# A change to a kernel

A Trainium2 kernel in raw Bass for eight cores. Each change is traced through the code before it is run; then its result is given, and at the end why.

## The inputs

From the reference program:

~~~python
kernel_name = 'mk_vit_tower_d1_tok_img4096_r4_a9e5e8'
~~~

The reference program's inputs, by name, type and shape, before any split over the cores:

~~~text
x: float32 [32, 64, 64, 2]
L0_tok_A_abslog: float32 [64, 64]
L0_tok_A_phase: float32 [64, 64]
L0_attn_Wq: float32 [1024, 4096]
L0_attn_Wk: float32 [1024, 1024]
L0_attn_Wv: float32 [1024, 1024]
L0_attn_Wo: float32 [4096, 1024]
L0_ffn_gate_w: float32 [8, 1024]
L0_ffn_base_w: float32 [1024, 1024]
L0_ffn_base_b: float32 [1024]
L0_ffn_lora_A: float32 [8, 16, 1024]
L0_ffn_lora_B: float32 [8, 1024, 16]
~~~

## The kernel

This version passes the check below. Parts that the changes do not touch are left out, as marked.

~~~python
from contextlib import ExitStack
import numpy as np
import concourse.bass as bass
from concourse import mybir
F32 = mybir.dt.float32
F16 = mybir.dt.float16
BF16 = mybir.dt.bfloat16
ALU = mybir.AluOpType
ACT = mybir.ActivationFunctionType
X = mybir.AxisListType.X
CORES = 8
P = 128
BATCH, POS, NST = 32, 64, 64
SEQS = BATCH // CORES
HID = 1024
HALF = HID // 2
TOK = SEQS * POS
TILES = TOK // P
KC = HID // P
HEADS, KVH, DH = 32, 8, 128
GRP = HEADS // KVH
H2 = GRP // 2
QW, KVW = GRP * DH, 2 * DH
GW = QW + KVW
STEPS = KVH * TILES
NE, RANK = 8, 16
ER = NE * RANK
AGW = ER + NE
PARTS = (F16, BF16)
# ... lines 30 to 32 left out
BIG = 1e30
COARSE = 16
FINE = HID // COARSE
HH = P // NST
HJ = POS // HH
CHUNK = 8
CHUNKS = HJ // CHUNK
MC = COARSE + 1
MAGIC = 12582912.0
PI = float(np.pi)
# ... lines 43 to 56 stand in the diff
WO_RING = 6
WO_LAG = 4
WO_EARLY = 3
def wo_slot(m):
    return m % WO_EARLY if m < 3 * WO_EARLY else m % (2 * WO_EARLY)
# ... lines 62 to 64 left out
WO_TAIL = {(0, "kvB"): [(0, 0), (0, 1)], (0, "t"): [(1, 0)], (0, "pt"): [(1, 1)], (0, "s"): [(2, 0), (2, 1)],
           (1, "v"): [(3, 0)], (1, "pt"): [(3, 1)]}
# ... lines 67 to 69 left out
def constants():
    p = np.arange(P)
    pos = p % POS
    inv = (1.0 / (np.float32(10000.0) ** (2.0 * np.arange(DH // 2, dtype=np.float32) / np.float32(DH)))).astype(np.float32)
    fr = pos[:, None].astype(np.float32) * inv[None, :]
    causal = pos[:, None] >= np.arange(POS)[None, :]
    s, t = p[:, None], p[None, :]
    mid = POS // 2 - 1
    cum = ((s % POS <= t % POS) * 1.0 - (s % POS <= mid) * 1.0) * (s // POS == t // POS) / 16.0
    mult = [FINE * a for a in range(COARSE)] + [1] + list(range(FINE))
    return {
        "ident": np.eye(P, dtype=np.float32),
        "rope": (np.sqrt(SCORE) * np.concatenate([np.cos(fr), np.sin(fr), -np.sin(fr)], axis=1)).astype(np.float32),
        "masks": np.concatenate([np.where(causal, 0.0, -BIG), (pos[:, None] <= np.arange(POS)[None, :]) * 1.0], axis=1).astype(np.float32),
        "cum": cum.astype(np.float32),
        "mult": np.broadcast_to(np.array(mult, np.float32), (P, len(mult))).copy(),
        "before": np.broadcast_to((np.arange(NE)[None, :] < np.arange(NE)[:, None]).astype(np.float32).reshape(1, NE * NE), (P, NE * NE)).copy(),
# ... lines 87 to 89 left out
class Region:
    def __init__(self, tensor, words):
        self.tensor, self.words, self.used = tensor, words, 0
    def take(self, *shape, dt=F32):
        n = int(np.prod(shape))
        w = n if dt == F32 else n // 2
        assert self.used + w <= self.words, (self.used, w, self.words)
        flat = self.tensor[:, self.used:self.used + w]
        self.used += w
        if dt != F32:
            flat = flat.bitcast(dt)
        names = "abcde"[:len(shape)]
        return flat.rearrange(f"p ({' '.join(names)}) -> p {' '.join(names)}", **dict(zip(names, shape)))
def positive(eng, sem, value):
    if value > 0:
        eng.wait_ge(sem, value)
def tokens_stage(nc, io, m):
    sem = m.sem
    params_in, mult_in, c_in = sem("params_in"), sem("mult_in"), sem("c_in")
    dec_arg, coarse_turns, fine_turns, mags, dec_done, coarse_trig, fine_trig = (sem("t_" + n) for n in
        ("dec_arg", "coarse_turns", "fine_turns", "mags", "dec_done", "coarse_trig", "fine_trig"))
    link, coeffs, coarse_done, fine_re, fine_im, g_pool, g_re, g_im = (sem("t_" + n) for n in
        ("link", "coeffs", "coarse_done", "fine_re", "fine_im", "g_pool", "g_re", "g_im"))
    h_done = sem("h_done")
    m.h_copied = [sem(f"h_copied{hh}") for hh in range(HH)]
    A = Region(m.work, m.work_words)
    params, cs = A.take(2, HJ), A.take(2, HJ, SEQS)
    mult = A.take(MC + FINE)
    u, small = A.take(HJ), A.take(11, HJ)
    t1, c1, d1, s1 = (A.take(HJ, MC) for _ in range(4))
    pre, pim = (A.take(HJ, COARSE) for _ in range(2))
    t2, c2, d2, s2 = (A.take(HJ, FINE) for _ in range(4))
    prod, cf = A.take(2, HJ, SEQS), A.take(2, HJ, SEQS)
    B = Region(m.base, m.base_words)
    gre, gim = (B.take(HJ, SEQS, COARSE) for _ in range(2))
    q1, q2, q3, q4 = (B.take(CHUNK, SEQS, COARSE) for _ in range(4))
    own = lambda hh: slice(hh * NST, (hh + 1) * NST)
    pH = [[m.bank[CHUNKS * hh + q][own(hh)].rearrange("p (j c a) -> p j c a", j=CHUNK, c=SEQS) for q in range(CHUNKS)] for hh in range(HH)]
    chunk = lambda q: slice(q * CHUNK, (q + 1) * CHUNK)
    mf = mult[:, MC:MC + FINE].unsqueeze(1).broadcast_to([P, CHUNK, FINE])
    mc = mult[:, 0:MC].unsqueeze(1).broadcast_to([P, HJ, MC])
    la, ph = params[:, 0, :], params[:, 1, :]
    by_fine = lambda x, q: x[:, chunk(q)].unsqueeze(2).broadcast_to([P, CHUNK, FINE])
    by_coarse = lambda x: x.unsqueeze(2).broadcast_to([P, HJ, MC])
# ... lines 134 to 137 left out
    def sync(sp):
        sp.dma_start(params.rearrange("p a j -> p (a j)"), io["params"]).then_inc(params_in, 16)
        sp.dma_start(cs.rearrange("p r j c -> p (r j c)"), io["x"]).then_inc(c_in, 16)
# ... lines 141 to 160 left out
    def tensor(pe):
        for q in range(CHUNKS):
# ... lines 163 to 166 left out
            for jj in range(CHUNK):
                j = q * CHUNK + jj
                for i, (w, e) in enumerate(((gre, c2), (gim, s2))):
                    for hh in range(HH):
                        last = nc.tensor.matmul(pH[hh][q][:, jj].rearrange("p c a -> p (c a)"), e[own(hh), j, :],
                                                w[own(hh), j].rearrange("p c a -> p (c a)"), start=(i == 0), stop=(i == 1),
                                                skip_group_check=True)
# ... lines 174 to 197 left out
    def copy(act, q, hh):
        act.wait_ge(h_done, q + 1)
        dst, src = copied(q, hh)
        nc.scalar.activation(dst, src, ACT.Copy).then_inc(m.h_copied[hh], 1)
    def copy_dve(dve, q, hh):
        dve.wait_ge(h_done, q + 1)
        dst, src = copied(q, hh)
        nc.vector.tensor_copy(dst, src).then_inc(m.h_copied[hh], 1)
    def vector(dve):
        v = nc.vector
        count = [0]
# ... lines 209 to 214 left out
        def reduced(t, k, angle, by, signal):
# ... lines 216 to 218 left out
            v.scalar_tensor_tensor(f(t), f(k), MAGIC, f(t), ALU.subtract, ALU.subtract).then_inc(signal, 1)
# ... lines 220 to 225 left out
        def factor(q):
# ... lines 227 to 229 left out
            v.tensor_tensor(gre[:, chunk(q)], q1, q2, ALU.subtract).then_inc(g_re, 1)
# ... lines 231 to 233 left out
            v.scalar_tensor_tensor(f(gim[:, chunk(q)]), f(q3), -1.0, f(q4), ALU.mult, ALU.subtract).then_inc(g_im, 1)
# ... lines 235 to 267 left out
        v.tensor_tensor(cf[:, 0], cf[:, 0], prod[:, 0], ALU.subtract).then_inc(link, 1)
        count[0] += 1
        v.tensor_tensor(cf[:, 1], cf[:, 1], prod[:, 1], ALU.add).then_inc(coeffs, 1)
# ... lines 271 to 281 left out
def norm_stage(nc, io, m):
    sem = m.sem
    rows_done, stats, var_ready, sd_ready, rs_ready, shift_ready, x_t, x_hi, x_lo = (sem("n_" + n) for n in
        ("rows_done", "stats", "var_ready", "sd_ready", "rs_ready", "shift_ready", "x_t", "x_hi", "x_lo"))
    xn_ready = [sem(f"n_xn_ready{t}") for t in range(TILES)]
    kept_rows = [sem(f"kept{t}") for t in range(TILES)]
# ... lines 288 to 291 left out
    xn = B.take(TILES, HID)
# ... lines 293 to 295 left out
    R = [m.bank[4 + i] for i in range(4)]
    pX = [[m.bank[2 * t + j][:].rearrange("p (c n) -> p c n", c=4) for j in range(2)] for t in range(TILES)]
    half = lambda j: slice(j * HALF, (j + 1) * HALF)
    def rows(pe):
        for hh in range(HH):
            pe.wait_ge(m.h_copied[hh], CHUNKS)
        for a in range(COARSE):
            last = nc.tensor.transpose(R[a // TURNS][:, (a % TURNS) * P:(a % TURNS + 1) * P], m.hT[:, a, :], m.ident[:])
            if a % TURNS == TURNS - 1:
                last.then_inc(rows_done, 1)
# ... lines 306 to 309 left out
    def keep(act, t, i):
        act.wait_ge(rows_done, i + 1)
        dst, src = kept(t, i)
        nc.scalar.activation(dst, src, ACT.Copy).then_inc(kept_rows[t], 1)
# ... lines 314 to 327 left out
    def normalise(dve):
# ... lines 329 to 334 left out
        for j in range(2):
            v.tensor_scalar(xn[:, 0, half(j)], m.ht[:, 0, half(j)], mv[:, 0, 0:1], rs[:, 0, :], ALU.subtract, ALU.mult).then_inc(xn_ready[0], 1)
# ... lines 337 to 340 left out
    def transposes(pe):
        for j in range(2):
            for t in range(TILES):
                pe.wait_ge(xn_ready[t], j + 1)
                for c in range(4 * j, 4 * j + 4):
                    last = nc.tensor.transpose(pX[t][j][:, c % 4, :], xn[:, t, c * P:(c + 1) * P], m.ident[:])
# ... lines 347 to 351 left out
    def high(act, j):
        for t in range(TILES):
            act.wait_ge(x_t, TILES * j + t + 1)
            nc.scalar.activation(columns(m.xh, t, j), features(t, j), ACT.Copy).then_inc(x_hi, 1)
    def low(dve, j):
        for t in range(TILES):
            dve.wait_ge(x_hi, TILES * j + t + 1)
            nc.vector.tensor_tensor(columns(m.xl, t, j), features(t, j), columns(m.xh, t, j), ALU.subtract).then_inc(x_lo, 1)
    return dict(rows=rows, keep=keep, moments=moments, variances=variances, root=root,
                normalise=normalise, normalise_act=normalise_act, transposes=transposes,
                high=high, low=low)
# ... lines 363 to 369 stand in the diff
        if piece[0] == "w":
            _, g, i = piece
            dst = [m.Wg[g % 2][x][:, 2 * i:2 * i + 2, :].rearrange("p k n -> p (k n)") for x in range(2)]
            src = io["wqkv"][g, :, 2 * i * GW:(2 * i + 2) * GW]
        elif piece[0] == "base":
            c = piece[1]
            dst, src = [m.BT[x][:, c, :] for x in range(2)], io["base"][c]
        elif piece == "ag":
            dst, src = [m.AG[x].rearrange("p k n -> p (k n)") for x in range(2)], io["ag"]
        else:
# ... lines 380 to 387 stand in the diff
        eng.dma_start(staged, src).then_inc(w_in[k % STAGE], 16)
    def high(act, k):
        staged, dst, _ = parts(k)
        act.wait_ge(w_in[k % STAGE], 16 * (k // STAGE + 1))
        if PIECES[k][0] == "w":
            positive(act, m.q_done, (PIECES[k][1] - 1) * TILES)
        nc.scalar.activation(dst[0], staged, ACT.Copy).then_inc(w_high, 1)
# ... lines 395 to 405 stand in the diff
    sem = m.sem
    wo_in = [sem(f"wo_in{i}") for i in range(2 * WO_EARLY)]
    wo_high, wo_low = sem("wo_high"), sem("wo_low")
    m.wo_used = sem("wo_used")
    N = 2 * HID
    D = Region(m.work, m.work_words)
    m.late = D.take(WO_EARLY, N)
    m.late_words = D.used
    early = Region(m.stage, STAGE * SLOT).take(WO_EARLY, N)
# ... lines 415 to 417 left out
    m.WoS = [[halves[i // per].take(N, dt=dt) for dt in PARTS] for i in range(WO_RING)]
    def low_done(eng, x):
        eng.wait_ge(wo_low, x + 1)
    def load(eng, x):
        slot, before = wo_slot(x), wo_before(x)
        if before is not None:
            low_done(eng, before)
        elif slot < WO_EARLY:
            m.weights_split(eng, len(PIECES))
        else:
            eng.wait_ge(m.o_copied, STEPS)
        turn = sum(wo_slot(y) == slot for y in range(x))
        eng.dma_start(slots[slot].rearrange("p (i n) -> p i n", i=2), io["wo"][x]).then_inc(wo_in[slot], 16)
    def high(act, x):
        slot = wo_slot(x)
        act.wait_ge(wo_in[slot], 16 * sum(wo_slot(y) == slot for y in range(x + 1)))
        if x < WO_RING:
            act.wait_ge(m.q_done, STEPS - TILES if x < per else STEPS)
        else:
            act.wait_ge(m.wo_used, x - WO_RING + 1)
        nc.scalar.activation(m.WoS[x % WO_RING][0], slots[slot], ACT.Copy).then_inc(wo_high, 1)
    def low(dve, x):
        slot, part = wo_slot(x), m.WoS[x % WO_RING]
        dve.wait_ge(wo_high, x + 1)
        nc.vector.tensor_tensor(part[1], slots[slot], part[0], ALU.subtract).then_inc(wo_low, 1)
    return dict(load=load, high=high, low=low, low_done=low_done)
def attention_stage(nc, io, m):
    sem, bank = m.sem, m.bank
    ident, rope, masks, cum, xh, xl = m.ident, m.rope, m.masks, m.cum, m.xh, m.xl
    W = Region(m.work, m.work_words)
    KV = W.take(2, TILES, KVW)
    K, V = KV[:, :, :, 0:DH], KV[:, :, :, DH:KVW]
    kx, gate, Ek, eGn = (W.take(TILES, DH) for _ in range(4))
    eG, KR, KD = (W.take(2, TILES, DH) for _ in range(3))
    kt1, kt2 = (W.take(TILES, 2, DH // 2) for _ in range(2))
    qnb, qsum, qrs = (W.take(2, GRP) for _ in range(3))
    knb, ksum, krs = (W.take(TILES) for _ in range(3))
# ... lines 455 to 469 stand in the diff
    kv_done, kv_copied, q_done = sem("kv_done"), sem("kv_copied"), sem("q_done")
    qmax_ready, q_read, qexp_done, q_roped, qrs_ready, q_decayed = (sem(n) for n in
        ("qmax_ready", "q_read", "qexp_done", "q_roped", "qrs_ready", "q_decayed"))
    kmax_ready, kexp_done, k_terms, k_roped, krs_ready, k_decayed = (sem(n) for n in
# ... lines 474 to 487 stand in the diff
            for name, lag in (odd if n % 2 else even):
                if lag is None:
                    if n // TILES < KVH:
                        fns[name](n // TILES)
                elif 0 <= n - lag < STEPS:
                    fns[name](n - lag, (n - lag) % 2)
                beside(n, name)
    def constants_low(pool):
        pool.wait_ge(m.ident_in, 16)
        nc.gpsimd.tensor_copy(m.identb[:], ident[:]).then_inc(mask_ready, 1)
        pool.wait_ge(m.consts_in, 48)
        nc.gpsimd.tensor_copy(m.maskb[:], masks[:, 0, :]).then_inc(mask_ready, 1)
    def tensor(pe, beside):
        mm = nc.tensor.matmul
        def project(out, g, t, cols, chunks):
            tok = slice(t * P, (t + 1) * P)
            for c in chunks:
                wv = [m.Wg[g % 2][i][:, c, cols] for i in range(2)]
                mm(out, xh[:, c, tok], wv[0], start=(c == 0), stop=False, skip_group_check=True)
# ... lines 507 to 527 stand in the diff
            pe.wait_ge(q_decayed, n + 1)
            pe.wait_ge(k_roped, g + 1)
# ... lines 530 to 536 stand in the diff
            for h in range(GRP):
                nc.tensor.transpose(TQ[:, h, :], QR[:, p, h, :], ident[:])
            for h in range(GRP):
                last = nc.tensor.transpose(TE[:, h, :], QD[:, p, h, :], ident[:])
            last.then_inc(t_done, 1)
        def q(n, p, chunks):
            return project(QP[p][:], n // TILES, n % TILES, slice(0, QW), chunks)
        def q_first(n, p):
            if n >= 2:
                pe.wait_ge(q_read, n - 1)
                pe.wait_ge(qexp_done, n - 1)
            q(n, p, range(KC // 2))
        def q_fifth(n, p):
            q(n, p, [KC // 2])
        def q_sixth(n, p):
            q(n, p, [KC // 2 + 1])
        def q_last(n, p):
            q(n, p, range(KC - 2, KC)).then_inc(q_done, 1)
        def cumulate(g):
            pe.wait_ge(gate_ready, g + 1)
            positive(pe, eG_done, g)
            positive(pe, kt_copied, TILES * g)
            mm(G.rearrange("p t d -> p (t d)"), cum[:], gate[:].rearrange("p t d -> p (t d)"), start=True, stop=True,
               skip_group_check=True).then_inc(G_done, 1)
        def scores(n, p):
            if n == 0:
                pe.wait_ge(mask_ready, 2)
# ... lines 564 to 576 stand in the diff
            last.then_inc(sc_done, 1)
# ... lines 578 to 584 stand in the diff
            positive(pe, o_copied, n)
            for b in range(2):
# ... lines 587 to 595 stand in the diff
        def q_exp(n, p):
            act.wait_ge(q_done, n + 1)
            act.wait_ge(qmax_ready, n + 1)
            positive(act, q_decayed, n - 1)
            for h in range(GRP):
                last = a(E[:, p, h, :], QP[p][:, h * DH:(h + 1) * DH], ACT.Exp, bias=qnb[:, p, h:h + 1],
                         accum_out=qsum[:, p, h:h + 1])
            last.then_inc(qexp_done, 1)
        def s_exp(n, p):
            act.wait_ge(smax_ready, n + 1)
            positive(act, p_ready, n - 1)
            for j in range(4):
                last = a(Es[:, p, j, :], SC[:, j, :], ACT.Exp, bias=snb[:, p, j:j + 1], accum_out=ssum[:, p, j:j + 1])
            last.then_inc(sexp_done, 1)
        def kv_copy(g):
            act.wait_ge(kv_done, TILES * (g + 1))
# ... lines 612 to 615 left out
            a(KV[:, g % 2], KVP, ACT.Copy).then_inc(kv_copied, 1)
        def gates(g):
            act.wait_ge(kv_copied, g + 1)
            positive(act, gate_ready, g)
# ... lines 620 to 624 left out
        def k_exp(g):
            act.wait_ge(kmax_ready, g + 1)
            positive(act, k_decayed, g)
            for t in range(TILES):
                last = a(Ek[:, t, :], K[:, g % 2, t, :], ACT.Exp, bias=knb[:, t:t + 1], accum_out=ksum[:, t:t + 1])
            last.then_inc(kexp_done, 1)
# ... lines 631 to 640 stand in the diff
            positive(act, q_decayed, TILES * (g - 1))
            positive(act, k_decayed, g)
            a(eG[:, g % 2], G, ACT.Exp)
            a(eGn, G, ACT.Exp, scale=-1.0).then_inc(eG_done, 1)
        def o_copy(n, p):
            act.wait_ge(o_done, 2 * (n + 1))
            g, t = n // TILES, n % TILES
            for b in range(2):
# ... lines 649 to 656 stand in the diff
        def rope_tab(table, dims):
            for _ in range(len(dims) - len(table.shape)):
                table = table.unsqueeze(1)
            return table.broadcast_to(dims)
        cos, sines = rope[:, 0, :], rope[:, 1:3, :]
        def q_max(n, p):
            dve.wait_ge(q_done, n + 1)
            positive(dve, qexp_done, n - 1)
            v.tensor_reduce(qnb[:, p, :], QP[p][:].rearrange("p (h d) -> p h d", h=GRP), X, ALU.max, negate=True).then_inc(qmax_ready, 1)
        def q_rope(n, p):
            q4 = QP[p][:].rearrange("p (h x d) -> p h x d", h=GRP, x=2)
            dims = [P, GRP, 2, DH // 2]
            dve.wait_ge(qexp_done, n + 1)
            positive(dve, q_roped, n)
            v.tensor_tensor(t1[:], q4, rope_tab(cos, dims), ALU.mult)
            v.tensor_tensor(t2[:, :, ::-1, :], q4, rope_tab(sines, dims), ALU.mult).then_inc(q_read, 1)
            dve.wait_ge(q_read, n + 1)
            positive(dve, t_done, n - 1)
            v.tensor_tensor(QR[:, p].rearrange("p h d -> p (h d)"), t1[:].rearrange("p h x d -> p (h x d)"),
                            t2[:].rearrange("p h x d -> p (h x d)"), ALU.add).then_inc(q_roped, 1)
        def q_decay(n, p):
            g, t = n // TILES, n % TILES
            dve.wait_ge(qexp_done, n + 1)
            dve.wait_ge(eG_done, g + 1)
            v.reciprocal(qrs[:, p, :], qsum[:, p, :]).then_inc(qrs_ready, 1)
            dve.wait_ge(qrs_ready, n + 1)
            positive(dve, t_done, n - 1)
# ... lines 684 to 693 stand in the diff
            dve.wait_ge(sexp_done, n + 1)
            v.reciprocal(srs[:, p, :], ssum[:, p, :]).then_inc(srs_ready, 1)
            dve.wait_ge(srs_ready, n + 1)
            positive(dve, pt_done, n - 1)
            v.tensor_tensor(PR[:, p], Es[:, p], srs[:, p, :].unsqueeze(2).broadcast_to([P, 4, POS]), ALU.mult).then_inc(p_ready, 1)
        def k_rope(g):
# ... lines 700 to 702 left out
            dve.wait_ge(kv_copied, g + 1)
            positive(dve, kexp_done, g)
            v.tensor_reduce(knb, Kg, X, ALU.max, negate=True).then_inc(kmax_ready, 1)
            positive(dve, k_roped, g)
            v.tensor_tensor(kt1[:], k4, rope_tab(cos, dims), ALU.mult)
            v.tensor_tensor(kt2[:, :, ::-1, :], k4, rope_tab(sines, dims), ALU.mult).then_inc(k_terms, 1)
            dve.wait_ge(k_terms, g + 1)
            positive(dve, t_done, TILES * (g - 1))
            v.tensor_tensor(KR[:, g % 2].rearrange("p t d -> p (t d)"), kt1[:].rearrange("p t x d -> p (t x d)"),
                            kt2[:].rearrange("p t x d -> p (t x d)"), ALU.add).then_inc(k_roped, 1)
# ... lines 713 to 725 stand in the diff
            v.reciprocal(krs, ksum).then_inc(krs_ready, 1)
            dve.wait_ge(krs_ready, g + 1)
            positive(dve, t_done, TILES * (g - 1))
# ... lines 729 to 743 stand in the diff
    D = Region(m.work, m.work_words)
    D.used = m.late_words
    xn, lw = D.take(TILES, HID), D.take(TILES, NE, RANK)
    x2h, x2l = D.take(TILES, KC, P, dt=F16), D.take(TILES, KC, P, dt=F16)
    lwh, lwl = D.take(TILES, P, dt=F16), D.take(TILES, P, dt=F16)
    st, mv, sd, rs = D.take(TILES, 2, 6), D.take(TILES, 2), D.take(TILES, 1), D.take(TILES, 1)
    carry = D.take(1)
    lg, ew, sel, rank, wf = (D.take(TILES, NE) for _ in range(5))
    gt, eq = D.take(TILES, NE, NE), D.take(TILES, NE, NE)
    top, ntop, wsum, wr = (D.take(TILES, 1) for _ in range(4))
    Y = [[bank[0], bank[1]], [bank[3], bank[2]]]
    XT = [bank[i][:].rearrange("p (c n) -> p c n", c=4) for i in (5, 6)]
    F = [[bank[7], bank[4]], [bank[3], bank[2]]]
    LG, LWT = bank[0], bank[1]
    y_done = [sem(f"y_done{t}") for t in range(TILES)]
    h2_ready, stats, var_ready, sd_ready, rs_ready, xn_ready, hb_ready = (sem("o_" + n) for n in
        ("h2_ready", "stats", "var_ready", "sd_ready", "rs_ready", "xn_ready", "hb_ready"))
    x_t, x_hi, x_lo, lg_done, top_ready, ew_ready, lw_ready, lw_t, lw_hi, lw_lo, f_done, fin_ready, out_done = (sem("o_" + n) for n in
        ("x_t", "x_hi", "x_lo", "lg_done", "top_ready", "ew_ready", "lw_ready", "lw_t", "lw_hi", "lw_lo", "f_done", "fin_ready", "out_done"))
    link, link2 = sem("o_link"), sem("o_link2")
    cols = lambda y: slice(y * HALF, (y + 1) * HALF)
    def project(pe, t, x, ys=(0, 1)):
        for y in ys:
            if x == 0:
                if t == 0:
                    pe.wait_ge(m.q_read, STEPS - 1 + y)
# ... lines 770 to 776 stand in the diff
            for i in range(2):
                head = 2 * x + i
                for part in range(2):
                    w = m.WoS[x % WO_RING][part][:, i * HID + y * HALF:i * HID + (y + 1) * HALF]
                    last = nc.tensor.matmul(Y[t][y][:], m.oT[:, t, head, :], w, start=(head == 0 and part == 0),
# ... lines 782 to 786 left out
    def x_transpose(pe, t):
        pe.wait_ge(xn_ready, t + 1)
        if t == 0:
            pe.wait_ge(m.pt_copied, STEPS)
            pe.wait_ge(m.kt_copied, STEPS)
        positive(pe, x_lo, t)
        for c in range(KC):
            last = nc.tensor.transpose(XT[c // 4][:, c % 4, :], xn[:, t, c * P:(c + 1) * P], m.ident[:])
        last.then_inc(x_t, 1)
    def gates(pe, t):
# ... lines 797 to 803 stand in the diff
            last = nc.tensor.matmul(LG[:, 0:AGW], x2l[:, t, c, :], m.AG[0][:, c, :], start=False, stop=(c == KC - 1))
        last.then_inc(lg_done, 1)
    def base(pe, t, y):
        mm = nc.tensor.matmul
        if t == 0:
            pe.wait_ge(m.o_copied, STEPS)
            m.weights_split(pe, len(PIECES))
        for c in range(KC):
            mm(F[t][y][:], x2h[:, t, c, :], m.BT[0][:, c, cols(y)], start=(c == 0), stop=False)
            mm(F[t][y][:], x2h[:, t, c, :], m.BT[1][:, c, cols(y)], start=False, stop=False)
            mm(F[t][y][:], x2l[:, t, c, :], m.BT[0][:, c, cols(y)], start=False, stop=False)
    def lw_transpose(pe, t):
        pe.wait_ge(lw_ready, t + 1)
        positive(pe, lw_lo, t)
        nc.tensor.transpose(LWT[:, 0:P], lw[:, t].rearrange("p e r -> p (e r)"), m.ident[:]).then_inc(lw_t, 1)
    def lora(pe, t):
        pe.wait_ge(lw_lo, t + 1)
        for y in range(2):
            for i, (w, x) in enumerate(((lwh, 0), (lwh, 1), (lwl, 0))):
# ... lines 823 to 827 left out
    def high(act, t):
        act.wait_ge(x_t, t + 1)
        for j in range(2):
            nc.scalar.activation(x2h[:, t, 4 * j:4 * j + 4, :], XT[j], ACT.Copy).then_inc(x_hi, 1)
# ... lines 832 to 834 left out
    def lw_high(act, t):
        act.wait_ge(lw_t, t + 1)
        nc.scalar.activation(lwh[:, t, :], LWT[:, 0:P], ACT.Copy).then_inc(lw_hi, 1)
    v = nc.vector
    def residual(dve, t):
        dve.wait_ge(y_done[t], 1)
        for y in range(2):
            hs = m.ht[:, t, cols(y)]
            v.tensor_tensor(hs, Y[t][y][:], hs, ALU.add).then_inc(h2_ready if y else stats, 1)
# ... lines 844 to 850 left out
    def normalise(dve, t):
# ... lines 852 to 855 left out
        v.tensor_scalar(xn[:, t, :], m.ht[:, t, :], mv[:, t, 0:1], rs[:, t, :], ALU.subtract, ALU.mult).then_inc(xn_ready, 1)
    def add_bias(pool, t):
        pool.wait_ge(xn_ready, t + 1)
        nc.gpsimd.tensor_tensor(m.ht[:, t, :], m.ht[:, t, :], m.bias[:], ALU.add).then_inc(hb_ready, 1)
    def low(dve, t):
        for j in range(2):
            dve.wait_ge(x_hi, 2 * t + j + 1)
            last = v.tensor_tensor(x2l[:, t, 4 * j:4 * j + 4, :], XT[j], x2h[:, t, 4 * j:4 * j + 4, :], ALU.subtract)
        last.then_inc(x_lo, 1)
    def gating(dve, t):
        dve.wait_ge(lg_done, t + 1)
        count = [6 * t]
        def step(ins):
            count[0] += 1
            ins.then_inc(link, 1)
            dve.wait_ge(link, count[0])
# ... lines 872 to 874 left out
        me, other = l.unsqueeze(2).broadcast_to([P, NE, NE]), l.unsqueeze(1).broadcast_to([P, NE, NE])
# ... lines 876 to 879 left out
        step(v.tensor_tensor(gt[:, t], gt[:, t], eq[:, t], ALU.add))
        step(v.tensor_reduce(rank[:, t, :], gt[:, t], X, ALU.add))
        step(v.tensor_scalar(sel[:, t, :], rank[:, t, :], 1.5, None, ALU.is_lt))
    def weights(dve, t):
        dve.wait_ge(ew_ready, t + 1)
        count = [4 * t]
        def step(ins):
            count[0] += 1
            ins.then_inc(link2, 1)
            dve.wait_ge(link2, count[0])
        step(v.tensor_tensor(ew[:, t, :], ew[:, t, :], sel[:, t, :], ALU.mult))
        step(v.tensor_reduce(wsum[:, t, :], ew[:, t, :], X, ALU.add))
        step(v.reciprocal(wr[:, t, :], wsum[:, t, :]))
        step(v.tensor_scalar(wf[:, t, :], ew[:, t, :], wr[:, t, :], LORA_SCALE, ALU.mult, ALU.mult))
        v.tensor_tensor(lw[:, t], LG[:, 0:ER].rearrange("p (e r) -> p e r", e=NE), wf[:, t, :].unsqueeze(2).broadcast_to([P, NE, RANK]),
                        ALU.mult).then_inc(lw_ready, 1)
    def lw_low(dve, t):
        dve.wait_ge(lw_hi, t + 1)
        v.tensor_tensor(lwl[:, t, :], LWT[:, 0:P], lwh[:, t, :], ALU.subtract).then_inc(lw_lo, 1)
    def finish(dve, t):
        dve.wait_ge(hb_ready, t + 1)
        for y in range(2):
            dve.wait_ge(f_done, 2 * t + y + 1)
            hs = m.ht[:, t, cols(y)]
            v.tensor_tensor(hs, F[t][y][:], hs, ALU.add).then_inc(fin_ready, 1)
    def store(eng, t):
        for y in range(2):
            eng.wait_ge(fin_ready, 2 * t + y + 1)
            eng.dma_start(io["out"][t * P:(t + 1) * P, cols(y)], m.ht[:, t, cols(y)]).then_inc(out_done, 16)
    def stored(eng):
        eng.wait_ge(out_done, 16 * 2 * TILES)
    return dict(project=project, x_transpose=x_transpose, gates=gates, base=base, lw_transpose=lw_transpose, lora=lora,
                           root=root, high=high, weigh=weigh, lw_high=lw_high, residual=residual, normalise=normalise,
                           add_bias=add_bias, low=low, gating=gating, weights=weights, lw_low=lw_low, finish=finish,
                           store=store, stored=stored)
def build(nc, io):
    with ExitStack() as ctx:
        m = Names()
        m.sb = lambda name, shape, dt=F32: ctx.enter_context(nc.sbuf_tensor(name, shape, dt))
        m.sem = lambda name: ctx.enter_context(nc.semaphore(name))
        m.work_words, m.base_words = 12800, KC * HID
        m.work, m.base = m.sb("work", [P, m.work_words]), m.sb("base_parts", [P, m.base_words])
        m.stage = m.sb("stage", [P, STAGE * SLOT])
        m.Wg_words = [m.sb(f"group{i}", [P, KC * GW]) for i in range(2)]
        m.oT_words = m.sb("oT", [P, TILES * HEADS * P // 2])
        m.Wg = [[r.take(KC, GW, dt=dt) for dt in PARTS] for r in (Region(w, KC * GW) for w in m.Wg_words)]
        base = Region(m.base, m.base_words)
        m.BT = [base.take(KC, HID, dt=dt) for dt in PARTS]
        m.hT = Region(m.oT_words, COARSE * SEQS * HJ).take(COARSE, SEQS * HJ)
        m.oT = m.oT_words[:].bitcast(BF16).rearrange("p (t h n) -> p t h n", t=TILES, h=HEADS)
        m.ht = m.sb("h_rows", [P, TILES, HID])
        m.xh, m.xl = m.sb("x_high", [P, KC, TOK], F16), m.sb("x_low", [P, KC, TOK], F16)
        m.AG = [m.sb(f"ag_part{i}", [P, KC, AGW], dt)[:] for i, dt in enumerate(PARTS)]
        m.LB = [m.sb(f"lb_part{i}", [P, HID], dt)[:] for i, dt in enumerate(PARTS)]
        m.ident, m.rope, m.masks = m.sb("ident", [P, P]), m.sb("rope", [P, 3, DH // 2]), m.sb("masks", [P, 2, POS])
        m.identb, m.maskb = m.sb("ident_bf16", [P, P], BF16), m.sb("mask_bf16", [P, POS], BF16)
        m.cum, m.before, m.bias = m.sb("cum", [P, P]), m.sb("before", [P, NE, NE]), m.sb("bias", [P, HID])
        m.eps, m.halfpi = m.sb("eps", [P, 1]), m.sb("halfpi", [P, 1])
        m.bank = [ctx.enter_context(nc.psum_tensor(f"bank{i}", [P, HALF], F32)) for i in range(8)]
        m.consts_in, m.ident_in, late_in, small = m.sem("consts_in"), m.sem("ident_in"), m.sem("late_in"), m.sem("small")
        tok = tokens_stage(nc, io, m)
        norm = norm_stage(nc, io, m)
        m.q_done = None
        wts = weights_stage(nc, io, m)
# ... lines 944 to 959 stand in the diff
            tok["sync"](sp)
            sp.dma_start(m.ident[:], io["ident"]).then_inc(m.ident_in, 16)
            for k in range(PAIRS):
                wts["load"](sp, k)
            sp.dma_start(m.rope[:].rearrange("p a b -> p (a b)"), io["rope"]).then_inc(m.consts_in, 16)
            sp.dma_start(m.masks[:].rearrange("p a b -> p (a b)"), io["masks"]).then_inc(m.consts_in, 16)
            sp.dma_start(m.cum[:], io["cum"]).then_inc(m.consts_in, 16)
            sp.dma_start(m.before[:].rearrange("p a b -> p (a b)"), io["before"]).then_inc(late_in, 16)
            sp.dma_start(m.bias[:], io["base_b"].rearrange("(a n) -> a n", a=1).broadcast_to([P, HID])).then_inc(late_in, 16)
            for k in range(PAIRS, len(PIECES)):
                wts["load"](sp, k)
            for x in range(WO_N):
                wo["load"](sp, x)
            for t in range(TILES):
                out["store"](sp, t)
            out["stored"](sp)
        @block.gpsimd
        def _(pool):
            tok["decays"](pool)
            tok["powers"](pool)
            for q in range(CHUNKS):
                tok["factors"](pool, q)
# ... lines 982 to 987 stand in the diff
        @block.tensor
        def _(pe):
            tok["tensor"](pe)
            pe.wait_ge(m.ident_in, 16)
            norm["rows"](pe)
            norm["transposes"](pe)
            def between(n, name):
                for x, y in WO_TAIL.get((n - STEPS, name), []):
# ... lines 996 to 1013 left out
        def _(act):
# ... lines 1015 to 1023 left out
            for k in range(PAIRS):
                wts["high"](act, k)
# ... lines 1026 to 1032 left out
            act.preload_act_table_set("natural_log_exp_and_others")
            norm["high"](act, 0)
            norm["high"](act, 1)
            def between(n, name):
                for k in highs.get((n, name), []):
# ... lines 1038 to 1043 stand in the diff
            act.preload_act_table_set("sqrt_and_others")
            out["root"](act, 0)
            out["high"](act, 0)
            out["root"](act, 1)
            out["weigh"](act, 0)
            out["high"](act, 1)
# ... lines 1050 to 1053 left out
        def _(dve):
# ... lines 1055 to 1063 left out
            norm["normalise"](dve)
            for j in range(2):
                norm["low"](dve, j)
            def between(n, name):
                for k in lows.get((n, name), []):
# ... lines 1069 to 1074 stand in the diff
            dve.wait_ge(late_in, 32)
            out["residual"](dve, 0)
            out["normalise"](dve, 0)
            out["low"](dve, 0)
# ... lines 1079 to 1082 left out
            out["low"](dve, 1)
# ... lines 1084 to 1089 left out
def kernel(x, L0_tok_A_abslog, L0_tok_A_phase, L0_attn_Wq, L0_attn_Wk, L0_attn_Wv, L0_attn_Wo, L0_ffn_gate_w, L0_ffn_base_w,
# ... lines 1091 to 1094 left out
    rows = lambda w, n: w.reshape(-1, P, n)
    heads = lambda w: np.asarray(w).reshape(HID, KVH, -1)
    wqkv = np.concatenate([heads(L0_attn_Wq), heads(L0_attn_Wk), heads(L0_attn_Wv)], axis=2)
    wqkv = wqkv.reshape(KC, P, KVH, GW).transpose(2, 1, 0, 3).reshape(KVH, P, KC * GW)
    ag = np.concatenate([np.asarray(L0_ffn_lora_A).reshape(ER, HID), np.asarray(L0_ffn_gate_w)], axis=0).T
    poles = np.stack([np.asarray(L0_tok_A_abslog), np.asarray(L0_tok_A_phase)])
    shared = {
        "wqkv": wqkv,
        "wo": np.asarray(L0_attn_Wo).reshape(WO_N, 2, P, HID).transpose(0, 2, 1, 3),
        "base": rows(np.asarray(L0_ffn_base_w).T, HID),
        "base_b": np.asarray(L0_ffn_base_b),
        "ag": ag.reshape(KC, P, AGW).transpose(1, 0, 2).reshape(P, KC * AGW),
# ... lines 1107 to 1113 left out
    io = {k: nc.dram_tensor(f"in_{k}", a.shape, mybir.dt.from_np(a.dtype), kind="ExternalInput").ap() for k, a in maps[0].items()}
    io["out"] = nc.dram_tensor("out_rows", (TOK, HID), F32, kind="ExternalOutput").ap()
    build(nc, io)
    maps = [{f"in_{k}": a for k, a in one.items()} for one in maps]
    done = run_bass_kernel_spmd(nc, maps, core_ids=list(range(CORES)))
    rows = np.concatenate([done.results[i]["out_rows"].reshape(1, HH, SEQS, HJ, HID) for i in range(CORES)], axis=0)
    return rows.transpose(0, 2, 1, 3, 4).reshape(BATCH, POS, HID)
~~~

## The check

Each version is built for the chip and then run in the instruction-level simulator with its race detector on. The run must end, and the outputs must be finite and agree with the reference within bounds. A version can fail by a data race, a semaphore race, a deadlock, NaN or inf, wrong values, a read of memory that it has not written, or a refusal by the build. The simulator fills memory that was never written with NaN and refuses most reads of bytes that still belong to an earlier tile.

## Change 1, to the kernel above

~~~diff
--- before.py
+++ after.py
@@ -43,14 +43,13 @@
 PAIRS = KC // 2
 AUX = ["ag"] + [("base", c) for c in range(KC)] + ["lb"]
 AUX_PER_GROUP = 2
-PIECES, GROUP_END, AUX_END = [], [], {}
+PIECES = []
 for g in range(KVH):
-    PIECES += [("w", g, i) for i in range(PAIRS)]
-    GROUP_END.append(len(PIECES))
-    if g:
-        for a in AUX[(g - 1) * AUX_PER_GROUP:g * AUX_PER_GROUP]:
-            PIECES.append(a)
-            AUX_END[a] = len(PIECES)
+    own = [("w", g, i) for i in range(PAIRS)]
+    aux = AUX[(g - 1) * AUX_PER_GROUP:g * AUX_PER_GROUP] if g else []
+    PIECES += own[:2] + aux + own[2:]
+SPLIT_BY = {a: k + 1 for k, a in enumerate(PIECES)}
+POOLED = [a[0] != "w" or a[1] == 0 for a in PIECES]
 STAGE = 4
 SLOT = 2 * GW
 WO_N = HEADS // 2
@@ -363,7 +362,7 @@
 def weights_stage(nc, io, m):
     sem = m.sem
     w_in = [sem(f"w_in{i}") for i in range(STAGE)]
-    w_high, w_first, w_ready = sem("w_high"), sem("w_first"), sem("w_ready")
+    w_high, w_pool, w_vec = sem("w_high"), sem("w_pool"), sem("w_vec")
     ring = Region(m.stage, STAGE * SLOT).take(STAGE, SLOT)
     def parts(k):
         piece = PIECES[k]
@@ -380,8 +379,8 @@
             dst, src = m.LB, io["lb"]
         return ring[:, k % STAGE, 0:src.shape[-1]], dst, src
     def split(eng, count):
-        positive(eng, w_first, min(count, PAIRS))
-        positive(eng, w_ready, count - PAIRS)
+        positive(eng, w_pool, sum(POOLED[:max(count, 0)]))
+        positive(eng, w_vec, count - sum(POOLED[:max(count, 0)]))
     def load(eng, k):
         staged, _, src = parts(k)
         split(eng, k - STAGE + 1)
@@ -395,11 +394,11 @@
     def low_pool(pool, k):
         staged, dst, _ = parts(k)
         pool.wait_ge(w_high, k + 1)
-        nc.gpsimd.tensor_tensor(dst[1], staged, dst[0], ALU.subtract).then_inc(w_first, 1)
+        nc.gpsimd.tensor_tensor(dst[1], staged, dst[0], ALU.subtract).then_inc(w_pool, 1)
     def low(dve, k):
         staged, dst, _ = parts(k)
         dve.wait_ge(w_high, k + 1)
-        nc.vector.tensor_tensor(dst[1], staged, dst[0], ALU.subtract).then_inc(w_ready, 1)
+        nc.vector.tensor_tensor(dst[1], staged, dst[0], ALU.subtract).then_inc(w_vec, 1)
     m.weights_split = split
     return dict(load=load, high=high, low=low, low_pool=low_pool)
 def wo_weights_stage(nc, io, m):
@@ -455,15 +454,15 @@
     snb, ssum, srs = (W.take(2, 4) for _ in range(3))
     E, QR, QD = (W.take(2, GRP, DH) for _ in range(3))
     t1, t2 = (W.take(GRP, 2, DH // 2) for _ in range(2))
-    QT, ET = W.take(2, 2, GRP, POS, dt=F16), W.take(2, GRP, POS)
-    KRT, KDT = W.take(2, P, dt=F16), W.take(P)
-    Lm, Es, PR = (W.take(2, 4, POS) for _ in range(3))
+    QT, ET = W.take(2, GRP, POS), W.take(2, GRP, POS)
+    KRT, KDT = W.take(P), W.take(P)
+    Es, PR = (W.take(2, 4, POS) for _ in range(2))
     PT = W.take(2, H2 * P)
     QP, KVP = bank[0:2], bank[2][:].rearrange("p (t d) -> p t d", t=TILES)
     TQ, TE = (bank[i][:].rearrange("p (h d) -> p h d", h=GRP) for i in (3, 4))
     KG = bank[5][:].rearrange("p (i d) -> p i d", i=4)
     G, KRP, KDP = KG[:, 0:TILES, :], KG[:, TILES, :], KG[:, TILES + 1, :]
-    SC, PTP = bank[6][:, 0:4 * POS].rearrange("p (j t) -> p j t", j=4), bank[6][:, 0:H2 * P]
+    SC = bank[6][:, 0:4 * POS].rearrange("p (j t) -> p j t", j=4)
     LT = bank[6][:, 4 * POS:].rearrange("p (h t) -> p h t", h=GRP)
     OP = [bank[i][:, 0:GRP * POS].rearrange("p (h t) -> p h t", h=GRP) for i in (7, 4)]
     own = lambda b: slice(b * POS, (b + 1) * POS)
@@ -474,14 +473,13 @@
         ("kmax_ready", "kexp_done", "k_terms", "k_roped", "krs_ready", "k_decayed"))
     kabs_done, knegexp_done, kln_done, gate_ready, G_done, eG_done = (sem(n) for n in
         ("kabs_done", "knegexp_done", "kln_done", "gate_ready", "G_done", "eG_done"))
-    t_done, kt_done, qt_copied, kt_high, kt_copied, qt_low = (sem(n) for n in
-        ("t_done", "kt_done", "qt_copied", "kt_high", "kt_copied", "qt_low"))
+    t_done, kt_done, qt_copied, kt_copied = (sem(n) for n in ("t_done", "kt_done", "qt_copied", "kt_copied"))
     sc_done, smax_ready, sexp_done, srs_ready, p_ready = (sem(n) for n in
         ("sc_done", "smax_ready", "sexp_done", "srs_ready", "p_ready"))
     pt_done, pt_copied, o_done, o_copied = (sem(n) for n in ("pt_done", "pt_copied", "o_done", "o_copied"))
     mask_ready = sem("mask_ready")
-    m.kv_copied, m.q_done, m.o_copied, m.q_read, m.qexp_done, m.qt_copied, m.qt_low = (
-        kv_copied, q_done, o_copied, q_read, qexp_done, qt_copied, qt_low)
+    m.kv_copied, m.q_done, m.o_copied, m.q_read, m.qexp_done, m.qt_copied = (
+        kv_copied, q_done, o_copied, q_read, qexp_done, qt_copied)
     m.kt_copied, m.pt_copied = kt_copied, pt_copied
     def run(even, odd, fns, beside):
         for n in range(STEPS + 3):
@@ -507,21 +505,25 @@
                 mm(out, xh[:, c, tok], wv[1], start=False, stop=False, skip_group_check=True)
                 last = mm(out, xl[:, c, tok], wv[0], start=False, stop=(c == KC - 1), skip_group_check=True)
             return last
-        def kv(g, t):
+        def kv(g, t, pieces=range(PAIRS)):
             positive(pe, kv_copied, g)
-            for i in range(PAIRS):
-                m.weights_split(pe, GROUP_END[g] - PAIRS + i + 1)
+            for i in pieces:
+                m.weights_split(pe, SPLIT_BY[("w", g, i)])
                 if g == 0 and t == 0:
                     pe.wait_ge(m.x_split, TILES * (i // 2 + 1))
                 last = project(KVP[:, t, :], g, t, slice(QW, GW), range(2 * i, 2 * i + 2))
-            last.then_inc(kv_done, 1)
+            if PAIRS - 1 in pieces:
+                last.then_inc(kv_done, 1)
         def kv_second(g):
             if g == 0:
                 kv(0, 0)
             kv(g, 1)
         def kv_first(g):
             if g + 1 < KVH:
-                kv(g + 1, 0)
+                kv(g + 1, 0, range(PAIRS // 2))
+        def kv_first_rest(g):
+            if g + 1 < KVH:
+                kv(g + 1, 0, range(PAIRS // 2, PAIRS))
         def transposes(n, p):
             g, t = n // TILES, n % TILES
             pe.wait_ge(q_roped, n + 1)
@@ -530,7 +532,6 @@
             pe.wait_ge(k_decayed, g + 1)
             positive(pe, qt_copied, 2 * n)
             positive(pe, kt_copied, n)
-            positive(pe, qt_low, n)
             positive(pe, o_copied, n - 1)
             nc.tensor.transpose(KRP, KR[:, g % 2, t, :], ident[:])
             nc.tensor.transpose(KDP, KD[:, g % 2, t, :], ident[:]).then_inc(kt_done, 1)
@@ -564,13 +565,11 @@
             positive(pe, pt_copied, n)
             mm(SC, m.identb[:], m.maskb[:].unsqueeze(1).broadcast_to([P, 4, POS]), start=True, stop=False, skip_group_check=True)
             pe.wait_ge(qt_copied, 2 * (n + 1))
-            pe.wait_ge(qt_low, n + 1)
             pe.wait_ge(kt_copied, n + 1)
             for hp in range(H2):
                 for b in range(2):
-                    rows = lambda x: QT[:, x, b, 2 * hp:2 * hp + 2, :].rearrange("p h t -> p (h t)")
-                    for i, (x, y) in enumerate(((0, 0), (0, 1), (1, 0))):
-                        mm(SC[:, 2 * hp + b, :], rows(x), KRT[:, y, own(b)], start=False, stop=(i == 2), skip_group_check=True)
+                    mm(SC[:, 2 * hp + b, :], QT[:, b, 2 * hp:2 * hp + 2, :].rearrange("p h t -> p (h t)"), KRT[:, own(b)],
+                       start=False, stop=True, skip_group_check=True)
             for b in range(2):
                 last = mm(LT[own(b)].rearrange("p h t -> p (h t)"), KDT[:, own(b)], ET[:, b].rearrange("p h t -> p (h t)"),
                           start=True, stop=True, skip_group_check=True)
@@ -578,7 +577,8 @@
         def p_transpose(n, p):
             pe.wait_ge(p_ready, n + 1)
             for hp in range(H2):
-                last = nc.tensor.transpose(PTP[:, hp * P:(hp + 1) * P], PR[:, p, 2 * hp:2 * hp + 2, :].rearrange("p b t -> p (b t)"), ident[:])
+                last = mm(LT[:, 2 * hp:2 * hp + 2, :].rearrange("p h t -> p (h t)"), PR[:, p, 2 * hp:2 * hp + 2, :].rearrange("p b t -> p (b t)"),
+                          ident[:], start=False, stop=True, is_transpose=True, skip_group_check=True)
             last.then_inc(pt_done, 1)
         def values(n, p):
             pe.wait_ge(pt_copied, n + 1)
@@ -587,9 +587,9 @@
                 mm(OP[b].rearrange("p h t -> p (h t)"), V[own(b), (n // TILES) % 2, n % TILES, :], PT[own(b), p, :],
                    start=True, stop=True, skip_group_check=True).then_inc(o_done, 1)
         pe.wait_ge(m.consts_in, 48)
-        run([("kvB", None), ("qa", 0), ("t", 1), ("q5", 0), ("pt", 2), ("q6", 0), ("qc", 0), ("s", 1), ("G", None), ("v", 2)],
-            [("qa", 0), ("q5", 0), ("q6", 0), ("qc", 0), ("t", 1), ("pt", 2), ("kvA", None), ("s", 1), ("v", 2)],
-            {"kvA": kv_first, "kvB": kv_second, "qa": q_first, "G": cumulate, "q5": q_fifth, "q6": q_sixth, "qc": q_last, "t": transposes,
+        run([("kvB", None), ("qa", 0), ("q5", 0), ("t", 1), ("q6", 0), ("pt", 2), ("qc", 0), ("s", 1), ("G", None), ("v", 2)],
+            [("qa", 0), ("q5", 0), ("q6", 0), ("qc", 0), ("kvA", None), ("t", 1), ("pt", 2), ("kvR", None), ("s", 1), ("v", 2)],
+            {"kvA": kv_first, "kvR": kv_first_rest, "kvB": kv_second, "qa": q_first, "G": cumulate, "q5": q_fifth, "q6": q_sixth, "qc": q_last, "t": transposes,
              "s": scores, "pt": p_transpose, "v": values}, beside)
     def scalar(act, beside):
         a = nc.scalar.activation
@@ -631,10 +631,10 @@
         def t_copy(n, p):
             act.wait_ge(kt_done, n + 1)
             positive(act, sc_done, n)
-            a(KRT[:, 0, :], KRP, ACT.Copy)
-            a(KDT, KDP, ACT.Copy).then_inc(kt_high, 1)
+            a(KRT, KRP, ACT.Copy)
+            a(KDT, KDP, ACT.Copy).then_inc(kt_copied, 1)
             act.wait_ge(t_done, n + 1)
-            for src, dst in ((TQ, QT[:, 0]), (TE, ET[:])):
+            for src, dst in ((TQ, QT), (TE, ET)):
                 a(dst.rearrange("p b h t -> p h b t"), src[:].rearrange("p h (b t) -> p h b t", b=2), ACT.Copy).then_inc(qt_copied, 1)
         def decays(g):
             act.wait_ge(G_done, g + 1)
@@ -649,8 +649,8 @@
                 dst = m.oT[:, :, g * GRP:(g + 1) * GRP, (2 * t + b) * HJ:(2 * t + b + 1) * HJ]
                 last = a(dst, OP[b].rearrange("p h (x j) -> p x h j", x=HH), ACT.Copy, scale=0.5)
             last.then_inc(o_copied, 1)
-        run([("qe", 1), ("se", 2), ("o", 3), ("kvc", None), ("kg", None), ("tc", 1), ("ke", None), ("d", None)],
-            [("qe", 1), ("se", 2), ("o", 3), ("tc", 1)],
+        run([("kvc", None), ("kg", None), ("tc", 1), ("ke", None), ("qe", 0), ("d", None), ("o", 2), ("se", 1)],
+            [("qe", 0), ("tc", 1), ("o", 2), ("se", 1)],
             {"kvc": kv_copy, "kg": gates, "ke": k_exp, "d": decays, "qe": q_exp, "tc": t_copy, "se": s_exp, "o": o_copy}, beside)
     def vector(dve, beside):
         v = nc.vector
@@ -684,10 +684,8 @@
             for h in range(GRP):
                 last = v.scalar_tensor_tensor(QD[:, p, h, :], E[:, p, h, :], qrs[:, p, h:h + 1], eG[:, g % 2, t, :], ALU.mult, ALU.mult)
             last.then_inc(q_decayed, 1)
-        def s_soft(n, p):
+        def s_max(n, p):
             dve.wait_ge(sc_done, n + 1)
-            positive(dve, pt_copied, n - 1)
-            v.scalar_tensor_tensor(Lm[:, p], LT, BIG, masks[:, 1, :].unsqueeze(1).broadcast_to([P, GRP, POS]), ALU.min, ALU.mult)
             positive(dve, sexp_done, n - 1)
             v.tensor_reduce(snb[:, p, :], SC, X, ALU.max, negate=True).then_inc(smax_ready, 1)
         def s_prob(n, p):
@@ -713,13 +711,6 @@
             dve.wait_ge(kln_done, g + 1)
             positive(dve, G_done, g)
             v.scalar_tensor_tensor(gate, Kg, 0.0, kx, ALU.min, ALU.subtract).then_inc(gate_ready, 1)
-        def k_tlow(n, p):
-            dve.wait_ge(kt_high, n + 1)
-            v.tensor_tensor(KRT[:, 1, :], KRP, KRT[:, 0, :], ALU.subtract).then_inc(kt_copied, 1)
-        def q_tlow(n, p):
-            dve.wait_ge(qt_copied, 2 * n + 1)
-            v.tensor_tensor(QT[:, 1].rearrange("p b h t -> p h b t"), TQ[:].rearrange("p h (b t) -> p h b t", b=2),
-                            QT[:, 0].rearrange("p b h t -> p h b t"), ALU.subtract).then_inc(qt_low, 1)
         def k_decay(g):
             dve.wait_ge(kexp_done, g + 1)
             dve.wait_ge(eG_done, g + 1)
@@ -729,15 +720,15 @@
             for t in range(TILES):
                 last = v.scalar_tensor_tensor(KD[:, g % 2, t, :], Ek[:, t, :], krs[:, t:t + 1], eGn[:, t, :], ALU.mult, ALU.mult)
             last.then_inc(k_decayed, 1)
-        def pt_add(n, p):
+        def pt_mask(n, p):
             dve.wait_ge(pt_done, n + 1)
             positive(dve, o_done, 2 * (n - 1))
-            v.tensor_tensor(PT[:, p, :], PTP, Lm[:, p].rearrange("p h t -> p (h t)"), ALU.add).then_inc(pt_copied, 1)
+            v.scalar_tensor_tensor(PT[:, p, :].rearrange("p (h t) -> p h t", h=GRP), LT, BIG,
+                                   masks[:, 1, :].unsqueeze(1).broadcast_to([P, GRP, POS]), ALU.min, ALU.mult).then_inc(pt_copied, 1)
         dve.wait_ge(m.consts_in, 48)
-        run([("qm", 1), ("ss", 2), ("qr", 1), ("qd", 1), ("sp", 2), ("kr", None), ("ktl", 1), ("qtl", 1), ("pta", 2)],
-            [("qm", 1), ("ss", 2), ("qr", 1), ("kd", None), ("qd", 1), ("sp", 2), ("ktl", 1), ("qtl", 1), ("pta", 2)],
-            {"kr": k_rope, "kd": k_decay, "qm": q_max, "qr": q_rope, "qd": q_decay, "ktl": k_tlow, "qtl": q_tlow, "ss": s_soft,
-             "sp": s_prob, "pta": pt_add}, beside)
+        run([("kr", None), ("ptm", 2), ("qm", 0), ("sm", 1), ("qr", 0), ("kd", None), ("qd", 0), ("sp", 1)],
+            [("qm", 0), ("qr", 0), ("ptm", 2), ("qd", 0), ("sm", 1), ("sp", 1)],
+            {"kr": k_rope, "kd": k_decay, "qm": q_max, "qr": q_rope, "qd": q_decay, "sm": s_max, "sp": s_prob, "ptm": pt_mask}, beside)
     return dict(tensor=tensor, scalar=scalar, vector=vector, constants_low=constants_low)
 def output_stage(nc, io, m, wo):
     sem, bank = m.sem, m.bank
@@ -770,7 +761,6 @@
                     pe.wait_ge(m.qexp_done, STEPS - 1 + y)
                 else:
                     pe.wait_ge(m.qt_copied, 2 * STEPS)
-                    pe.wait_ge(m.qt_low, STEPS)
                     pe.wait_ge(m.kv_copied, KVH)
             pe.wait_ge(m.o_copied, ((2 * x + 1) // GRP + 1) * TILES)
             wo["low_done"](pe, x)
@@ -797,7 +787,7 @@
         pe.wait_ge(x_lo, t + 1)
         pe.wait_ge(h2_ready, t + 1)
         positive(pe, lw_ready, t)
-        m.weights_split(pe, AUX_END["ag"])
+        m.weights_split(pe, SPLIT_BY["ag"])
         for c in range(KC):
             nc.tensor.matmul(LG[:, 0:AGW], x2h[:, t, c, :], m.AG[0][:, c, :], start=(c == 0), stop=False)
             nc.tensor.matmul(LG[:, 0:AGW], x2h[:, t, c, :], m.AG[1][:, c, :], start=False, stop=False)
@@ -944,16 +934,16 @@
         att = attention_stage(nc, io, m)
         wo = wo_weights_stage(nc, io, m)
         out = output_stage(nc, io, m, wo)
-        highs, lows = {}, {}
+        highs, lows, aside = {}, {}, []
         for g in range(1, KVH):
-            n, w = (g - 1) * TILES, GROUP_END[g] - PAIRS
-            end = GROUP_END[g + 1] - PAIRS if g + 1 < KVH else len(PIECES)
-            aux = list(range(w + PAIRS, end))
-            highs.update({(n, "qe"): [w], (n, "tc"): [w + 1], (n, "d"): [w + 2], (n + 1, "qe"): [w + 3], (n + 1, "tc"): aux})
-            lows.update({(n, "sp"): [w], (n, "pta"): [w + 1], (n + 1, "ss"): [w + 2], (n + 1, "sp"): [w + 3],
-                         (n + 1, "pta"): aux[:1], (n + 2, "ss"): aux[1:]})
-        wo_highs = {(STEPS - 2, "d"): [0], (STEPS - 1, "qe"): [1], (STEPS - 1, "tc"): [2], (STEPS, "qe"): [3], (STEPS, "o"): [4], (STEPS, "tc"): [5]}
-        wo_lows = {(STEPS - 1, "ss"): [0], (STEPS - 1, "pta"): [1], (STEPS, "ss"): [2], (STEPS, "pta"): [3], (STEPS + 1, "pta"): [4, 5]}
+            n = (g - 1) * TILES
+            w = [SPLIT_BY[("w", g, i)] - 1 for i in range(PAIRS)]
+            aux = list(range(w[1] + 1, w[2]))
+            highs.update({(n - 1, "tc"): w[:1], (n - 1, "se"): w[1:2], (n, "kg"): aux, (n, "se"): w[2:]})
+            lows.update({(n - 1, "sm"): w[:1], (n, "kr"): w[1:2] if n else [], (n, "sp"): w[2:3], (n + 1, "qm"): w[3:]})
+            aside += [(n, k) for k in aux]
+        wo_highs = {(STEPS - 1, "qe"): [0], (STEPS - 1, "tc"): [1], (STEPS - 1, "se"): [2], (STEPS, "tc"): [3], (STEPS, "se"): [4, 5]}
+        wo_lows = {(STEPS - 1, "sm"): [0], (STEPS - 1, "sp"): [1], (STEPS, "ptm"): [2], (STEPS, "sp"): [3], (STEPS + 1, "ptm"): [4, 5]}
         block = ctx.enter_context(nc.Block())
         @block.sync
         def _(sp):
@@ -982,6 +972,9 @@
             for k in range(PAIRS):
                 wts["low_pool"](pool, k)
             att["constants_low"](pool)
+            for n, k in aside:
+                pool.wait_ge(m.q_done, n + 1)
+                wts["low_pool"](pool, k)
             pool.wait_ge(late_in, 32)
             for t in range(TILES):
                 out["add_bias"](pool, t)
@@ -1038,6 +1031,8 @@
                     wts["high"](act, k)
                 for x in wo_highs.get((n, name), []):
                     wo["high"](act, x)
+            for i in range(2):
+                wts["high"](act, SPLIT_BY[("w", 1, i)] - 1)
             att["scalar"](act, between)
             for x in range(WO_RING, WO_N):
                 wo["high"](act, x)
@@ -1069,6 +1064,8 @@
                     wts["low"](dve, k)
                 for x in wo_lows.get((n, name), []):
                     wo["low"](dve, x)
+            for i in range(2):
+                wts["low"](dve, SPLIT_BY[("w", 1, i)] - 1)
             att["vector"](dve, between)
             for x in range(WO_RING, WO_N):
                 wo["low"](dve, x)
~~~

### Trace

1. Hunks in order.
 - Constants: `PIECES` becomes two group pieces, aux, two group pieces; `SPLIT_BY`, `POOLED` are new.
 - `weights_stage`: `w_pool`, `w_vec` replace `w_first`, `w_ready`.
 - Attention allocation: `QT`, `KRT` become fp32 without parts, `Lm` goes, `PTP` goes.
 - Semaphores `kt_high`, `qt_low` go.
 - `kv` is divided (`kvA`, `kvR`).
 - `scores` uses fp32 operands.
 - `p_transpose` accumulates into `LT` in bank 6.
 - ACT `t_copy`; the DVE low parts go; `pt_mask` replaces `s_soft`+`pt_add`.
 - Three new schedules.
 - Output stage drops `qt_low`, uses `SPLIT_BY["ag"]`.
 - `highs`, `lows`, `aside`, `wo_highs`, `wo_lows`, and pre-loop high/low of two pieces.

2. Piece numbers. Group 0 is 0-3. Group 1 is 4,5, aux 6,7, then 8,9. Group 2 is 10,11, 12,13, 14,15. Group 5 has base7 and lb at 30,31; group 6 is 34-37, group 7 is 38-41; 42 in all. `a[0] != "w"` gives True for "ag" and "lb". So Pool takes 0-3, 6,7, 12,13 and so on, and DVE takes the others. `split(10)` is w_pool 6 and w_vec 4, which are 0-3,6,7 and 4,5,8,9. The counts are exact only if each engine goes in index order.

3. Is that order kept? ACT: 0-3, then 4,5 before the loop, (0,kg) 6,7, (0,se) 8,9, (1,tc) 10, (1,se) 11, (2,kg) 12,13, (2,se) 14,15. DVE: 4,5, (0,sp) 8, (1,qm) 9, (1,sm) 10, (2,kr) 11, (2,sp) 14, (3,qm) 15. Pool walks `aside` upwards. The keys at -1 and the empty `(0,"kr")` are covered by the pre-loop calls. `beside` runs even when a lagged function is skipped. Each semaphore has one incrementing engine.

4. Ring loads. Load 8 needs `split(5)`: pool 4, vec 1, met before the loop. Load 13 needs `split(10)`, whose last is low 9 at (1,qm); its high is at (2,kg). Load 21 needs low 17 at (4,kr), its high being (4,se), behind `qe(4)`. Load 39 needs low 35 at (10,kr). Load 41 needs low 37 at (11,qm), high at (12,se). No load depends on a later high. Pool's `q_done, n + 1` is met by `qc(n)`.

5. Overwrites of `Wg[g % 2]`. `high` waits `(PIECES[k][1] - 1) * TILES`: piece 10 waits q_done 2, so q(0), q(1) and the earlier kv(0) have finished, as the Trainium skill states matmuls complete in program order. DVE lows follow through w_high. Base piece 7 now goes into `base_parts` at (0,kg), sooner than before. `kvc(0)` waits kv_done 2, behind `x_split` up to 4, whose definition stands in left-out lines; kg follows it on the ACT queue. `gre`/`xn` share those bytes, and kv could not have been projected before `xn` was transposed.

6. Deadlock, step 0. PE: kvB, q(0), then G(0) waits gate_ready 1. ACT: kvc, kg, ke, qe(0), d(0). DVE: kr(0) including the gate, qm(0), qr(0), kd(0), qd(0). kr needs kg; qe needs qm; d needs G; kd needs d. No cycle. Step 1: kvA needs pieces 4,5; t(0) needs qd(0); kvR needs low 9 after qm(1), and q_done 2 precedes it; s(0), tc(0), sm(0), se(0), sp(0) follow.

7. Step 2. PE: kvB(1), qa, q5, t(1), q6, pt(0), qc, s(1), G(1), v(0). DVE: kr(1), ptm(0), qm(2), sm(1), qr(2), kd, qd, sp(1). ACT: kvc, kg, tc(1), ke, qe(2), d(1), o(0), se(1). pt(0) needs sp(0) from step 1; s(1) needs pt_copied 1 and tc(1), both earlier; qe(2) precedes d(1), so qr(2) is released; se(1) needs sm(1), and v(0) comes after G. The order closes. Odd step 3 has ptm(1) ahead of sm(2), and s(2) between them.

8. Tail. Step 16: the first Wo product needs low 0 at (15,sm) and q_read 15, 16. (16,s) needs low 2 after ptm(14), behind pt(14) earlier on PE. High 5's staging slot is that of Wo 2, freed at (16,ptm), before (16,se). (17,pt) needs low 3 at (16,sp), behind se(15), o(14), v(14): all step 16. `wo_before` is left out; reuse at distance 3 follows from `wo_slot`.

9. Space: `KV` to `krs`/`srs` 4150 words, E/QR/QD to 7222, t1/t2 8246, QT/ET 9270, KRT/KDT 9526, Es/PR 10550, PT 11062, against 12800.

10. Bank 6 bits. Does `start=False` in `p_transpose` add or overwrite? `mm(SC, ..., start=True)` clears the bank, SC accumulates to its end, then the LT products with `start=True` clear partitions 0-63 and 64-127 in turn and set the LT columns. Nothing else starts in bank 6 before pt(n): s(n+1) is later on PE. The Trainium skill's PSUM page says set bits accumulate, and the never-adding transpose is that of 1- or 2-byte elements; this one is fp32. It does not state the fp32 add outright, so some risk remains.

11. Layout. PR's partition is (h', t), its free part (b, s). The transpose gives (b, s) by (h', t), at `LT[:, 2hp:2hp+2]`; LT already has keys at `own(b)`. `min` then mask on the sum equals the old sum, since P is zero where masked. An overflowing LT is still cut by BIG.

12. Bank 6 access: sm then se through smax_ready, pt through p_ready, ptm through pt_done, next s through `positive(pe, pt_copied, n)`. All serial. `scalar_tensor_tensor` has one PSUM input, legal.

13. Other banks. Bank 5: t(2g) waits q_decayed, behind eG_done; G waits `kt_copied, TILES * g`. Bank 4: t(n) waits `o_copied, n - 1`, and v(n-1) follows s(n), which waits `qt_copied, 2 * (n + 1)`. Bank 3 has lost its DVE reader, so dropping `qt_low` in `project` is sound. Bank 2 between kvA and kvR: no other start there, and kv_done comes once, with piece 3.

14. Buffers. KRT/QT/ET: `positive(act, sc_done, n)`. PT: `o_done, 2 * (n - 1)`. PR: `pt_done, n - 1`. QR/QD: `t_done, n - 1`. With the shorter DVE lag the `t_done` and `pt_done` waits come one step sooner, and the PE work they wait for still stands in an earlier step. The reuse waits of `kv_copy` are in left-out lines.

15. Removed names `GROUP_END`, `AUX_END`, `qt_low` have no remaining printed use. Nothing was found. The riskiest access is the accumulating transpose in bank 6, supported by the LT `start=True` products that leave the bits set; if it overwrote, values would be wrong. The forecast is a pass.

Verdict before the run: it passes the check (chance of passing: 82 in 100).

### Result

The version passed the check. It also gave the right result on a Trainium2 chip.

## Why change 1 passed

A near version failed with a data race:

~~~text
RaceCondition: Single-core race (core 0)
READ(stage) without proper synchronization with prior op WRITE(stage) that updates w_in1 to 48, but this READ only waited on w_in1 >= 32. The prior op is SDMA packets on HWDGE queue of SP (qSPDynamicHW) engines 0,1,2,3,4,5,6,7,8,9,10,11,12,13,14,15 (#17 on engine 0).
Prior Instruction I-77 :  SP DMACopy wait:S[w_vec]>=2 out=[dt.float32@stage_set+1536:[[6144, 128], [1, 1536]]] in=[dt.float32@in_wqkv_set+791040:[[6144, 128], [1, 1536]]] queue=qSPDynamicHW mode=Copy oob_is_err=True cce_op=AluOpType.bypass single_packet=False ant_dge_precooked=True  update:S[w_in1]+=16
[cut]
~~~

From that version to this one:

~~~diff
--- before.py
+++ after.py
@@ -941,5 +941,5 @@
             aux = list(range(w[1] + 1, w[2]))
             highs.update({(n - 1, "tc"): w[:1], (n - 1, "se"): w[1:2], (n, "kg"): aux, (n, "se"): w[2:]})
-            lows.update({(n - 1, "sm"): w[:1], (n, "kr"): w[1:2], (n, "sp"): w[2:3], (n + 1, "qm"): w[3:]})
+            lows.update({(n - 1, "sm"): w[:1], (n, "kr"): w[1:2] if n else [], (n, "sp"): w[2:3], (n + 1, "qm"): w[3:]})
             aside += [(n, k) for k in aux]
         wo_highs = {(STEPS - 1, "qe"): [0], (STEPS - 1, "tc"): [1], (STEPS - 1, "se"): [2], (STEPS, "tc"): [3], (STEPS, "se"): [4, 5]}
~~~

The easiest place to break was the count that releases the staging ring. `low` runs pieces 4 and 5 before `att["vector"]`, through `SPLIT_BY[("w", 1, i)] - 1`, and each run adds 1 to `w_vec`. For g = 1, n is 0. The key `(-1, "sm")` is never reached, but `(0, "kr")` is, since `run` calls `beside` for every name. `w[1:2] if n else []` keeps that list empty, so each piece is lowered once.

The near version had plain `w[1:2]`, so piece 5 was lowered again at `(0, "kr")`. Its first lowering brings `w_vec` to 2. Load 9 waits `split(6)`, which is `w_pool` 4 and `w_vec` 2, then refills slot 1 and takes `w_in1` to 48.

The message shows that DMA: `S[w_vec]>=2`, `stage_set+1536` (slot 1), source offset 791040 = 786432 + 4608, which is group 1, pair 3, piece 9. The reader is cut from the message. It can only be the repeated low of piece 5: the high and the first low of that piece come before this DMA through `w_vec` 2, while the repeat's `w_high` wait of 6 implies only `w_in1` 32.

The deciding rule comes from the code: a load may refill a slot once the counted lows say its reader is done, so each piece must be lowered exactly once.

The trace in hindsight. The forecast was right. Step 3 decided it: it ran both key tables in index order and noted that "the empty `(0,"kr")`" is covered by the calls before the loop, the very point on which the near version failed. Step 4 then rested soundly on those counts. The open doubt of step 10, whether an fp32 transpose with `start=False` adds onto `LT`, is settled by the check for the simulator and by the correct chip result for trn2. Steps 5, 8 and 14 leaned on left-out lines (the definition of `x_split`, `wo_before`, the waits in `kv_copy`) and said so.

To carry over. When work is hoisted ahead of a loop driven by a table of step keys, check that no reachable key still schedules the same piece, because the first run's increment already releases the ring slot, and the repeat then reads it while it is being refilled.
